# A change to a kernel

A Trainium2 kernel in raw Bass. Each change is traced through the code before it is run; then its result is given, and at the end why.

## The inputs

The reference program's inputs, by name, type and shape:

~~~text
x: float32 [10000, 512]
src: int32 [20000]
dst: int32 [20000]
L0_gnn_Wl0: float32 [512, 512]
L0_gnn_bl0: float32 [512]
L0_gnn_Wr0: float32 [512, 512]
L0_gnn_a0: float32 [512]
L0_gnn_Wl1: float32 [512, 512]
L0_gnn_bl1: float32 [512]
L0_gnn_Wr1: float32 [512, 512]
L0_gnn_a1: float32 [512]
L0_gnn_Wl2: float32 [512, 512]
L0_gnn_bl2: float32 [512]
L0_gnn_Wr2: float32 [512, 512]
L0_gnn_a2: float32 [512]
L0_ffn_Wr: float32 [512, 8]
L0_ffn_br: float32 [8]
L0_ffn_W1: float32 [8, 512, 64]
L0_ffn_b1: float32 [8, 64]
L0_ffn_W2: float32 [8, 64, 512]
L0_ffn_b2: float32 [8, 512]
~~~

## The kernel

This version passes the check below. Parts that the changes do not touch are left out, as marked.

~~~python
from contextlib import ExitStack
import concourse.bass as bass
from concourse import mybir
ALU = mybir.AluOpType
ACT = mybir.ActivationFunctionType
AX = mybir.AxisListType
F32 = mybir.dt.float32
F32R = mybir.dt.float32r
BF16 = mybir.dt.bfloat16
I32 = mybir.dt.int32
U32 = mybir.dt.uint32
P = 128
# ... lines 13 to 18 left out
def at(i, c, ring):
    return i * ring + c, c % ring, i + c // ring
def build(nc, x, src, dst, Wl, bl, Wr, al, Wg, bg, W1, b1, W2, b2, out):
    N, D = x.shape
    E = src.shape[0]
    X = W1.shape[0]
    F = W1.shape[2]
    C = D // P
    LAYERS = len(Wl)
    NT = -(-N // P)
# ... lines 29 to 31 left out
    PAIRS = NT // 2
    assert D == 512 and X * F == 512 and X == 8 and NT == 2 * PAIRS + 1 and ET == 4 * PAIRS + 1
    EB = ET - P
    ZERO = ET * P
    BLOCKS = [(0, P), (1, EB)]
    def uses(slot):
        return PAIRS + (slot == 0)
    y_d = nc.dram_tensor("y_rows", (NT * P, D), F32, kind="Internal").ap()
    s_d = nc.dram_tensor("sum_rows", (ET * P + 1, D), F32, kind="Internal").ap()
    b2_d = nc.dram_tensor("b2_rows", (4 * X, D), F32, kind="Internal").ap()
    with ExitStack() as ctx:
# ... lines 43 to 46 left out
        def sem(name):
            return ctx.enter_context(nc.semaphore(name))
        def sems(name, n):
            return [sem(f"{name}{k}") for k in range(n)]
        res = sb("res", [P, NT, D])
        wz_at = nc.sbuf_base
        wz = sb("wz", [P, C, D])
        rows_at = nc.sbuf_base
        rows = sb("rows", [P, RING, D])
        wy_at = rows_at + 16 * D
        outs_at = nc.sbuf_base
        outs = sb("outs", [P, 4, D])
        hw_at = nc.sbuf_base
        hw = sb("hw", [P, C, D])
        hTs_at = nc.sbuf_base
        hTs = sb("hTs", [P, 2, C, P])
        bvec_at = nc.sbuf_base
        bvec = sb("bvec", [P, D])
        acol = sb("acol", [P, 2, C])
        ident = sb("ident", [P, P])
        iota = sb("iota", [P, P])
        lists_at = nc.sbuf_base
        lists = sb("lists", [P, 2 * ET])
        nodeI = sb("nodeI", [P, NT], I32)
        rdeg = sb("rdeg", [P, NT])
        small = sb("small", [P, 9])
        ixf, half, scrap = small[:, 0:4].bitcast(I32), small[:, 4:5], small[0:1, 5:9]
        wgs = sb("wgs", [P, C, X])
        bgs = sb("bgs", [P, X])
        st = sb("st", [P, 2, 17])
        sm = sb("sm", [P, 2, 8 * X])
        LG, EX, TOP, CW, HIGH, LOW = (X * k for k in (0, 1, 2, 3, 4, 6))
        STAT, MEAN, VAR, RSTD, SHIFT, LOWEST, SUM, INV, IDX, TOPW = 0, 6, 7, 8, 9, 10, 11, 12, 13, 15
        op = sb("op", [P, 2, 8])
        LO, HI, DST, START, HEAD, BEGUN, NEXT, PREV = range(8)
        hTs0 = hTs[:, 0].rearrange("p c n -> p (c n)")
# ... lines 83 to 92 stand in the diff
        w_low = nc.alloc_sbuf_tensor_at("w_low", [P, C, D], F32R, offset=wz_at)
        w_part = nc.alloc_sbuf_tensor_at("w_part", [P, C, D], F32R, offset=outs_at)
        w_cross = nc.alloc_sbuf_tensor_at("w_cross", [P, C, D], F32R, offset=hw_at)
        x_high = nc.alloc_sbuf_tensor_at("x_high", [P, D], F32R, offset=hTs_at)
        x_low = nc.alloc_sbuf_tensor_at("x_low", [P, D], F32R, offset=bvec_at)
        x_cross = nc.alloc_sbuf_tensor_at("x_cross", [P, 2, D], F32R, offset=outs_at + 8 * D)
        lows = nc.alloc_sbuf_tensor_at("lows", [P, RING, D], F32R, offset=rows_at)
        sel = nc.alloc_sbuf_tensor_at("sel", [P, 4, P], F32R, offset=hTs_at)
        lower, ones, first = (hTs[:, 0, k, :] for k in range(3))
        onehot = hTs1.bitcast(BF16).rearrange("p (g n) -> p g n", g=4)
        mendM = hTs1[:, 0:2 * ET].rearrange("p (b t) -> p b t", b=2)
        openlo = [hTs1[:, 320:320 + P], outs[:, 3, 320:320 + P]]
        loT = outs[:, 3, 0:ET]
        hiT = outs[:, 3, ET:2 * ET]
        counts, colsum, starts, work = (outs[:, 2, 80 * k:80 * k + NT] for k in range(4))
        dstT = outs[:, 2, 320:320 + ET]
        def tmp(k, n=P):
            return res[:, NT - 8 + k // 4, (k % 4) * P:(k % 4) * P + n]
# ... lines 111 to 116 stand in the diff
        group, is_low, is_high = (tmp(-4)[0:4 * X, k:k + 1] for k in range(3))
        group = group.bitcast(I32)
        def int_rows(name, b):
            return tmp(ints[name][b]).bitcast(I32)
        def flt_rows(name, b):
            return tmp(flts[name][b])
        psT = [pb(f"psT{s}", [P, D]) for s in range(2)]
        psY = [pb(f"psY{s}", [P, D]) for s in range(2)]
        psS = [pb(f"psS{s}", [P, D]) for s in range(2)]
        psH = pb("psH", [P, D])
        psM = pb("psM", [P, D])
        def psZ(l, s):
            return (psY[s] if l == 0 else (psH, psM)[s])[:, :]
        ids_pad = sem("ids_pad")
        ids_in = sem("ids_in")
# ... lines 132 to 137 stand in the diff
        acol_in = sem("acol_in")
        high_parts = sem("high_parts")
        low_parts = sem("low_parts")
        xh_set = sem("xh_set")
        xl_set = sem("xl_set")
        xd_set = sems("xd_set", 2)
        hh_ps = sem("hh_ps")
        ll_ps = sem("ll_ps")
        neg_ps = sems("neg_ps", 2)
        neg_set = sems("neg_set", 2)
        acol_set = sem("acol_set")
        wide = sems("wide", 2)
        zero_set = sem("zero_set")
        zero_st = sem("zero_st")
        rows_set = sem("rows_set")
        lists_ps = sem("lists_ps")
        lists_set = sem("lists_set")
        plan_in = sem("plan_in")
        plan_ps = sem("plan_ps")
        plan_rp = sem("plan_rp")
        plan_hf = sem("plan_hf")
        plan_done = sem("plan_done")
        wy_in = sem("wy_in")
        wz_in = sem("wz_in")
        bvec_in = sem("bvec_in")
        avec_in = sem("avec_in")
# ... lines 164 to 166 left out
        vchain = sem("vchain")
# ... lines 168 to 171 left out
        y_ps = sems("y_ps", 2)
# ... lines 173 to 190 left out
        mend_ps = sem("mend_ps")
        mend_add = sem("mend_add")
        mend_st = sem("mend_st")
# ... lines 194 to 196 left out
        cw_set = sems("cw_set", 2)
        hg_sb = sems("hg_sb", 2)
        cw_ps = sems("cw_ps", 2)
        cw_sb = sems("cw_sb", 2)
        hT_ps = sems("hT_ps", 2)
        hT_sb = sems("hT_sb", 2)
        o_ps = sems("o_ps", 2)
# ... lines 204 to 206 left out
        def all_turns(eng, signals, rounds, step=1):
            for slot, s in enumerate(signals):
                eng.wait_ge(s, rounds * uses(slot) * step)
# ... lines 210 to 214 left out
        def each_pair(eng, step, fresh):
            for i in turns(eng, PAIRS, fresh):
                for c in range(2):
                    step(i, c)
            step(PAIRS, 0)
        def span(eng, first, last):
            if eng is nc.tensor:
                yield from range(first, last)
            else:
                with eng.Fori(first, last) as i:
                    yield i
        def each_split(eng, step):
            for c in range(2):
                step(0, c)
            for i in span(eng, 1, PAIRS - 1):
                for c in range(2):
                    step(i, c)
            for t in range(NT - 3, NT):
                step(t // 2, t % 2)
        def each_four(eng, step, fresh):
            for i in turns(eng, PAIRS, fresh):
                for c in range(4):
                    step(i, c)
            step(PAIRS, 0)
# ... lines 239 to 266 left out
        def rows_of(t, n=P):
            return slice(t * P, t * P + n) if isinstance(t, int) else bass.ds(t * P, n)
# ... lines 269 to 282 left out
        def _(sp):
            def load_w(buf, w, signal):
                sp.dma_start(buf[:, :, :], w.rearrange("(c p) n -> p c n", p=P)).then_inc(signal, 16)
            def load_row(buf, v, signal):
                sp.dma_start(buf[:, :], v.partition_broadcast(P)).then_inc(signal, 16)
            def store_y(i, c, k):
                t, s, n = at(i, c, 2)
                sp.wait_ge(y_sb[s], k * uses(s) + n + 1)
                sp.dma_start(y_d[rows_of(t)], outs[:, s, :]).then_inc(y_st[s], 16)
            sp.wait_ge(ids_pad, 2)
            for name, v in (("src", src), ("dst", dst)):
                sp.dma_start(int_rows(name, 0), v[0:P * P].rearrange("(t p) -> t p", p=P)).then_inc(ids_in, 16)
                sp.dma_start(int_rows(name, 1)[0:EB - 1], v[P * P:E - ER].rearrange("(t p) -> t p", p=P))\
                  .then_inc(ids_in, 16)
                sp.dma_start(int_rows(name, 1)[EB - 1:EB, 0:ER], v[E - ER:E].rearrange("(t p) -> t p", p=ER))\
                  .then_inc(ids_in, 16)
            load_w(wy, Wl[0], wy_in)
            for k in range(4):
                sp.dma_start(b2raw[k * X:(k + 1) * X, :], b2).then_inc(b2_in, 16)
            sp.wait_ge(zero_set, 1)
            sp.dma_start(s_d[ZERO:ZERO + 1], zeros[0:1, :]).then_inc(zero_st, 16)
            load_w(wz, Wr[0], wz_in)
            load_row(bvec, bl[0], bvec_in)
            load_row(bgs, bg, small_in)
            with nc.allow_non_contiguous_dma(reason="one slope a partition"):
                for l in range(LAYERS - 1):
                    sp.dma_start(acol[:, l, :], al[l].rearrange("(c p) -> p c", p=P)).then_inc(acol_in, 16)
# ... lines 310 to 316 stand in the diff
                    stored(sp, b, l)
                    if b == 0:
                        sp.wait_ge(seg_ps[START_SLOT[b]], (l + 1) * uses(START_SLOT[b]))
                    sp.dma_start(rows[0:r, START_SLOT[b], :], starts_d[b * P:b * P + r]).then_inc(mend_in[b], 16)
                for g in range(4):
                    sp.wait_ge(seg_ps[g], (l + 1) * uses(g))
                if l + 1 < LAYERS:
                    load_w(wy, Wl[l + 1], wy_in)
                else:
                    for e in range(X):
                        sp.dma_start(wy[:, :, e * F:(e + 1) * F], W1[e].rearrange("(c p) f -> p c f", p=P))\
# ... lines 328 to 334 stand in the diff
                        load_x(sp, 0, c, outs, var_in, 1, xe_in)
                all_turns(sp, z_sb, l + 1)
# ... lines 337 to 343 stand in the diff
                sp.wait_ge(o_sb[s], n + 1)
                sp.dma_start(out[rows_of(t, r)], kept(t, r)).then_inc(o_st[s], 16)
            for c in (2, 3):
                load_x(sp, 0, c, outs, var_in, 1, xe_in)
            for i in turns(sp, PAIRS - 2, True):
                for c in range(2):
                    load_x(sp, i, c + 4, outs, var_in, 1, xe_in)
                    store_out(i, c)
            load_x(sp, PAIRS, 0, outs, var_in, 1, xe_in)
            for c in range(4):
                store_out(PAIRS - 2, c)
            store_out(PAIRS, 0, NR)
            all_turns(sp, o_st, 1, 16)
            sp.wait_ge(zero_st, 16)
        @block.gpsimd
        def _(pool):
# ... lines 360 to 363 left out
            pool.iota(iota[:, :], pattern=[[1, P]], base=0, channel_multiplier=0,
                      allow_small_or_imprecise_dtypes=True).then_inc(const_set, 1)
            pool.memset(ident[:, :], 0.0).then_inc(const_set, 1)
# ... lines 367 to 370 left out
            pool.affine_select(out=ident[:, :], in_=ident[:, :], compare_op=ALU.not_equal, fill=1.0, base=0,
# ... lines 372 to 375 left out
            for b, r in BLOCKS:
                pool.iota(op[:, b, START:START + 1], pattern=[[0, 1]], base=b * P * P, channel_multiplier=P,
                          allow_small_or_imprecise_dtypes=True).then_inc(const_set, 1)
            pool.iota(group, pattern=[[0, 1]], base=0, channel_multiplier=1).then_inc(const_set, 1)
# ... lines 380 to 407 left out
            for l in range(LAYERS):
# ... lines 409 to 416 left out
                for b, r in BLOCKS:
# ... lines 418 to 420 left out
                    last = P * P - 1 if b == 0 else ZERO
                    pool.indirect_dma_start(out=rows[0:r, g, :], out_offset=None, in_=s_d[0:last + 1],
                                            in_offset=bass.IndirectOffsetOnAxis(ap=ixf[0:r, b:b + 1], axis=0),
                                            bounds_check=last).then_inc(mend_g[b], 16)
# ... lines 425 to 434 left out
                if l + 1 < LAYERS:
                    for t in range(NT):
                        gather_node(t // 2, t % 2, l)
            gather_node(0, 0, LAYERS - 1)
            gather_node(0, 1, LAYERS - 1)
            def scale_shift(i, c):
# ... lines 441 to 443 left out
                pool.tensor_tensor(st[:, s, SHIFT:SHIFT + 1], st[:, s, MEAN:MEAN + 1], st[:, s, RSTD:RSTD + 1],
                                   ALU.mult).then_inc(shift_in[s], 1)
            for i in range(PAIRS - 1):
                for c in range(2):
                    scale_shift(i, c)
                    gather_node(i, c + 2, LAYERS - 1, var_in)
            scale_shift(PAIRS - 1, 0)
            gather_node(PAIRS, 0, LAYERS - 1, var_in)
# ... lines 452 to 454 left out
        def _(pe):
            def transposes(dest, tile, signal=None):
                for c in range(C):
                    mm = pe.transpose(dest[:, c * P:(c + 1) * P], tile[:, c * P:(c + 1) * P], ident[:, :])
                if signal is not None:
                    mm.then_inc(signal, 1)
            def product(dest, xT, w, signal=None, last=True):
                for c in range(C):
                    mm = pe.matmul(dest, xT[:, c, :], w[:, c, :], start=(c == 0), stop=(last and c == C - 1))
                if signal is not None:
                    mm.then_inc(signal, 1)
            def turn_lists():
                pe.wait_ge(rows_set, 1)
                for b, r in BLOCKS:
                    for k, name in enumerate(("src", "lo", "hi", "head")):
                        mm = pe.transpose(psS[b][:, k * P:k * P + r], flt_rows(name, b)[0:r, :], ident[0:r, 0:r])
# ... lines 471 to 480 left out
            def y_product(i, c, k):
# ... lines 482 to 484 left out
                kept_product(psY[s][:, :], t, wy, y_ps[s])
            def y_high(i, c, k):
# ... lines 487 to 489 left out
                for q in range(C):
                    mm = pe.matmul(psY[s][:, :], x_high[:, q * P:(q + 1) * P], w_high[:, q, :],
                                   start=(q == 0), stop=False, skip_group_check=True)
                mm.then_inc(hh_ps, 1)
            def y_low(i, c, k):
                t, s, n = at(i, c, 2)
                pe.wait_ge(xl_set, (k - 1) * NT + t + 1)
                for q in range(C):
                    mm = pe.matmul(psY[s][:, :], x_low[:, q * P:(q + 1) * P], w_low[:, q, :],
                                   start=False, stop=(q == C - 1), skip_group_check=True)
                mm.then_inc(ll_ps, 1)
            def y_cross(i, c, k):
# ... lines 502 to 504 left out
                for q in range(C):
                    mm = pe.matmul(psY[s][:, :], x_cross[:, s, q * P:(q + 1) * P], w_cross[:, q, :],
                                   start=False, stop=(q == C - 1), skip_group_check=True)
                mm.then_inc(y_ps[s], 1)
            def count(i, c, start=False):
                t, g, n = at(i, c, 4)
                pe.wait_ge(oh_set[g], 2 * (n + 1))
                pe.matmul(psH[:, 0:NT], onehot[:, g, 0:P], onehot[:, g, P:P + NT], start=start, stop=True,
# ... lines 513 to 533 left out
            def dense(k):
# ... lines 535 to 538 left out
                def tile(i, c):
                    first = isinstance(i, int) and i + c == 0
                    last = isinstance(i, int) and 2 * i + c + 1 == NT
# ... lines 542 to 544 left out
                    if not (first or last):
# ... lines 546 to 552 left out
            def plan_counts():
# ... lines 554 to 557 left out
                for b, r in BLOCKS:
                    mm = pe.transpose(psH[:, (1 + b) * P:(1 + b) * P + r], openlo[b][0:r, :], ident[0:r, 0:r])
                mm.then_inc(plan_ps, 1)
            def plan_heads():
                pe.wait_ge(plan_rp, 1)
                for b, r in BLOCKS:
                    mm = pe.matmul(psS[b][0:r, 0:NT], openlo[b][:, 0:r], starts, start=True, stop=True)
# ... lines 565 to 577 left out
            def segment_sum(i, c, l):
# ... lines 579 to 585 left out
                pe.matmul(psS[g % 2][:, :], sel[:, g, :], highs[:, g, :], start=True, stop=False)
                pe.matmul(psS[g % 2][:, :], sel[:, g, :], lows[:, t % RING, :], start=False, stop=True)\
                  .then_inc(seg_ps[g], 1)
            pe.wait_ge(const_set, 10)
            for l in range(LAYERS):
# ... lines 591 to 616 left out
                for b, r in BLOCKS:
                    for kb, kr in BLOCKS[b:]:
                        pe.wait_ge(mend_in[kb], 16 * (l + 1))
                        mm = pe.matmul(psS[b][0:r, :], mendM[0:kr, kb, b * P:b * P + r],
                                       rows[0:kr, START_SLOT[kb], :], start=(kb == b), stop=(kb == 1))
                    mm.then_inc(mend_ps, 1)
                for node in late[2:]:
                    z_product(*node, l)
            def x_turn(i, c):
                t, s, n = at(i, c, 2)
                pe.wait_ge(xn_ready[s], LAYERS * uses(s) + n + 1)
                pe.wait_ge(xT_sb[s], n)
                transposes(psT[s], rows[:, 2 + s, :], xT_ps[s])
            def router(i, c, first=False):
                t, s, n = at(i, c, 2)
                pe.wait_ge(xT_sb[s], n + 1)
                _, so, no = at(i, c - 1, 2)
                if not first:
                    pe.wait_ge(lg_sb[so], no + 1)
                product(psM[:, 0:X], xTs[:, s], wgs, lg_ps[s])
# ... lines 637 to 643 stand in the diff
                pe.wait_ge(hg_sb[s], n + 1)
                if not first:
                    pe.wait_ge(hT_sb[so], no + 1)
                    pe.wait_ge(cw_sb[so], no + 1)
                transposes(psS[0], outs[:, 2 + s, :], hT_ps[s])
                pe.wait_ge(cw_set[s], n + 1)
                pe.transpose(psS[1][0:4 * X, 0:P], sm[:, s, HIGH:HIGH + 4 * X], ident[:, :])\
                  .then_inc(cw_ps[s], 1)
            def down(i, c, first=False):
                t, s, n = at(i, c, 2)
                _, so, no = at(i, c - 1, 2)
                if not first:
                    pe.wait_ge(o_sb[so], no + 1)
# ... lines 657 to 668 stand in the diff
            pe.wait_ge(b2_back, 16)
            for i in turns(pe, PAIRS - 1, True):
                for c in (1, 2):
                    start = isinstance(i, int) and c == 1
                    x_turn(i, c + 1)
                    router(i, c)
                    hidden_turn(i, c - 1, start)
                    up(i, c)
                    down(i, c - 1, start)
            x_turn(PAIRS - 1, 2)
            for c in (1, 2):
                router(PAIRS - 1, c)
                hidden_turn(PAIRS - 1, c - 1)
                up(PAIRS - 1, c)
                down(PAIRS - 1, c - 1)
# ... lines 684 to 686 left out
        def _(act):
            def copy(o, i_, signal):
                act.activation(o, i_, ACT.Copy).then_inc(signal, 1)
            def keep_xT(i, c, k):
                t, s, n = at(i, c, 2)
                act.wait_ge(xT_ps[s], k * uses(s) + n + 1)
                if k == 0:
                    copy(kept(t), psT[s][:, :], xT_kept[s])
                    return
                act.activation(psS[s][:, :], psT[s][:, :], ACT.Relu, scale=-1.0).then_inc(neg_ps[s], 1)
                act.wait_ge(neg_ps[s], (k - 1) * uses(s) + n + 1)
                for q in range(C):
                    x_ = act.activation(part(t, q), psS[s][:, q * P:(q + 1) * P], ACT.Copy,
                                        scale=acol[:, k - 1, q:q + 1])
                x_.then_inc(neg_set[s], 1)
            def widen(i, c, k):
                t, s, n = at(i, c, 2)
                act.wait_ge(ll_ps, (k - 1) * NT + t + 1)
                act.activation(psY[s][:, :], psY[s][:, :], ACT.Copy, scale=1.0 + 1.0 / STEP).then_inc(wide[s], 1)
            def take_y(i, c, k):
                t, s, n = at(i, c, 2)
                act.wait_ge(y_ps[s], k * uses(s) + n + 1)
                act.wait_ge(y_st[s], 16 * (k * uses(s) + n))
                copy(outs[:, s, :], psY[s][:, :], y_sb[s])
            def high(i, c, l):
# ... lines 712 to 714 left out
                copy(highs[:, g, :], rows[:, t % RING, :], hi_set[g])
            def take_sums(i, c, l):
# ... lines 717 to 719 left out
                copy(outs[:, g, :], psS[g % 2][:, :], seg_sb[g])
            def load_z(l):
                act.dma_start(wz[:, :, :], Wr[l].rearrange("(c p) n -> p c n", p=P)).then_inc(wz_in, 16)
                all_turns(act, xd_set, l)
                act.dma_start(bvec[:, :], bl[l].partition_broadcast(P)).then_inc(bvec_in, 16)
            def store_sums(i, c, l):
                t, g, n = at(i, c, 4)
                act.wait_ge(seg_sb[g], l * uses(g) + n + 1)
                act.dma_start(s_d[rows_of(t)], outs[:, g, :]).then_inc(seg_st[g], 16)
            act.wait_ge(acol_set, 1)
            for l in range(LAYERS):
# ... lines 731 to 755 left out
                if l == 0:
                    take_y(PAIRS, 0, l)
                    act.wait_ge(b2_st, 16)
                all_turns(act, y_ps, l + 1)
# ... lines 760 to 770 left out
            def take_xT(i, c):
                t, s, n = at(i, c, 2)
                act.wait_ge(xT_ps[s], LAYERS * uses(s) + n + 1)
                act.wait_ge(y_ps[s], LAYERS * uses(s) + n)
                copy(xTs[:, s].rearrange("p c n -> p (c n)"), psT[s][:, :], xT_sb[s])
            def exps(i, c):
                t, s, n = at(i, c, 2)
                act.wait_ge(lg_sb[s], n + 1)
                act.activation(sm[:, s, EX:EX + X], sm[:, s, LG:LG + X], ACT.Exp, scale=-1.0,
                               bias=st[:, s, LOWEST:LOWEST + 1], accum_out=st[:, s, SUM:SUM + 1])\
                   .then_inc(p_sb[s], 1)
            def norm(i, c):
                t, s, n = at(i, c, 2)
                act.wait_ge(shift_in[s], n + 1)
                act.activation(rows[:, 2 + s, :], kept(t), ACT.Identity, scale=st[:, s, RSTD:RSTD + 1],
                               bias=st[:, s, SHIFT:SHIFT + 1]).then_inc(xn_ready[s], 1)
            def take_hT(i, c):
                t, s, n = at(i, c, 2)
                act.wait_ge(o_ps[s], n)
# ... lines 790 to 796 stand in the diff
            take_xT(0, 0)
            norm(0, 1)
            exps(0, 0)
            take_xT(0, 1)
# ... lines 801 to 815 stand in the diff
            done = [0]
            def link(ins):
                done[0] += 1
                ins.then_inc(vchain, 1)
                dve.wait_ge(vchain, done[0])
            def linker(tile, per):
                k = [0]
                base = done[0]
                def one(ins):
                    k[0] += 1
                    ins.then_inc(vchain, 1)
                    dve.wait_ge(vchain, tile * per + (base + k[0]))
                    assert k[0] <= per
                return one
            def copy(o, i_):
                return dve.tensor_copy(o, i_)
# ... lines 832 to 842 left out
            def set_heads():
# ... lines 844 to 854 left out
                for b, r in BLOCKS:
# ... lines 856 to 858 left out
                    dve.tensor_tensor(val[0:r, 1:P], val[0:r, 1:P], iota[0:r, 1:P], ALU.mult).then_inc(vchain, 1)
                done[0] += 6
                dve.wait_ge(vchain, done[0])
                for b, r in BLOCKS:
                    val = flt_rows("val", b)
                    link(dve.tensor_tensor_scan(flt_rows("head", b)[0:r], val[0:r], val[0:r], 0.0,
                                                ALU.max, ALU.max))
                dve.sem_inc(rows_set, 1)
            def take_lists():
                dve.wait_ge(lists_ps, 2)
                for b, r in BLOCKS:
                    for k, table in enumerate((srcT[:, :], loT, hiT, headT[:, :])):
                        dve.tensor_copy(table[:, b * P:b * P + r], psS[b][:, k * P:k * P + r]).then_inc(vchain, 1)
                done[0] += 8
                dve.wait_ge(vchain, done[0])
                dve.sem_inc(lists_set, 1)
            def split_b2():
                dve.wait_ge(b2_in, 64)
                link(dve.tensor_scalar(group, group, 3, 1, ALU.arith_shift_right, ALU.bitwise_and))
                link(copy(is_low, group))
                link(dve.tensor_scalar(is_high, is_low, -1.0, 1.0, ALU.mult, ALU.add))
# ... lines 880 to 886 stand in the diff
                carry(0)
                one(dve.bn_stats(st[:, s, STAT:STAT + 6], node_rows))
                carry(1)
                one(dve.bn_aggr(st[:, s, MEAN:MEAN + 2], st[:, s, STAT:STAT + 6]))
                variance(s)
            def variance(s):
                var = st[:, s, VAR:VAR + 1]
                dve.tensor_scalar(var, var, EPS, None, ALU.add).then_inc(var_in[s], 1)
            def norm_x(i, c, one=None):
                t, s, n = at(i, c, 2)
                dve.wait_ge(x_in[s], 16 * (n + 1))
                moments(s, rows[:, s, :], one or linker(t, 2))
            def norm_x_end(i, c):
                t, s, n = at(i, c, 2)
                dve.wait_ge(xT_ps[s], n)
                dve.wait_ge(rstd_in[s], n + 1)
                dve.tensor_scalar(rows[:, 2 + s, :], rows[:, s, :], st[:, s, MEAN:MEAN + 1],
                                  st[:, s, RSTD:RSTD + 1], ALU.subtract, ALU.mult).then_inc(xn_ready[s], 1)
            def one_hot(i, c):
                t, g, n = at(i, c, 4)
                dve.wait_ge(oh_used[g], n)
                dve.tensor_scalar(onehot[:, g, 0:P], iota[:, :], col(loT, t), None, ALU.is_equal)\
                   .then_inc(oh_set[g], 1)
                dve.tensor_scalar(onehot[:, g, P:P + NT], iota[:, 0:NT], col(hiT, t), None, ALU.is_equal)\
                   .then_inc(oh_set[g], 1)
            norm_x(0, 0, link)
            split_dst()
            norm_x_end(0, 0)
            dve.wait_ge(acol_in, 16 * (LAYERS - 1))
            dve.tensor_scalar(acol[:, :, :], acol[:, :, :], -1.0, None, ALU.mult).then_inc(acol_set, 1)
            set_heads()
            norm_x(0, 1, link)
# ... lines 919 to 922 left out
            norm_x(0, 2, link)
# ... lines 924 to 934 left out
            def make_plan():
                for g in range(4):
                    dve.wait_ge(oh_used[g], uses(g))
                link(copy(counts, psH[:, 0:NT]))
                link(dve.tensor_scalar(rdeg[:, :], counts, 1.0, None, ALU.max))
                link(dve.reciprocal(rdeg[:, :], rdeg[:, :]))
                link(dve.scalar_tensor_tensor(dstT, hiT, float(P), loT, ALU.mult, ALU.add))
                for b, r in BLOCKS:
                    link(dve.tensor_scalar(openlo[b][0:r, :], iota[0:r, :], op[0:r, b, LO:LO + 1], None,
# ... lines 944 to 946 left out
                link(copy(colsum, psM[:, P:P + NT]))
                link(dve.tensor_tensor_scan(work, ones[:, 0:NT], colsum, 0.0, ALU.mult, ALU.add))
                link(dve.tensor_tensor(work, work, colsum, ALU.subtract))
                link(dve.tensor_tensor(starts, work, psM[:, 0:NT], ALU.add))
                for b, r in BLOCKS:
                    link(copy(openlo[b][:, 0:r], psH[:, (1 + b) * P:(1 + b) * P + r]))
                dve.sem_inc(plan_rp, 1)
                link(dve.tensor_scalar(work, counts, 0.0, None, ALU.is_gt))
                link(dve.scalar_tensor_tensor(work, starts, float(-ZERO), work, ALU.add, ALU.mult))
                link(dve.tensor_scalar(nodeI[:, :], work, float(ZERO), None, ALU.add))
                dve.wait_ge(plan_hf, 1)
                for b, r in BLOCKS:
                    def o(k):
                        return op[0:r, b, k:k + 1]
                    link(dve.scalar_tensor_tensor(work[0:r], iota[0:r, 0:NT], o(HI), psS[b][0:r, 0:NT],
                                                  ALU.is_equal, ALU.mult))
                    link(dve.tensor_reduce(o(HEAD), work[0:r], AX.X, ALU.add))
                    link(dve.tensor_tensor(o(BEGUN), o(HEAD), o(START), ALU.is_lt))
                    link(dve.tensor_scalar(o(PREV), o(START), float(-P), None, ALU.add))
                    link(dve.scalar_tensor_tensor(o(NEXT), o(HEAD), o(PREV), o(BEGUN), ALU.is_ge, ALU.mult))
                    link(copy(ixf[0:r, b:b + 1], o(HEAD)))
                    link(dve.scalar_tensor_tensor(o(NEXT), o(HEAD), float(-FAR), o(NEXT), ALU.add, ALU.mult))
                    link(dve.tensor_scalar(ixf[0:r, 2 + b:3 + b], o(NEXT), float(FAR), None, ALU.add))
                    link(dve.tensor_scalar(mendM[0:r, b, :], psM[0:r, 2 * P:2 * P + ET], o(DST), o(BEGUN),
                                           ALU.is_equal, ALU.mult))
                dve.sem_inc(plan_done, 1)
            def take_z(i, c, l):
                t, s, n = at(i, c, 2)
                dve.wait_ge(z_ps[s], l * uses(s) + n + 1)
                dve.tensor_tensor(kept(t), psZ(l, s), bvec[:, :], ALU.add).then_inc(z_sb[s], 1)
            def select(i, c, l):
                t, g, n = at(i, c, 4)
                dve.wait_ge(seg_ps[g], l * uses(g) + n)
                dve.tensor_scalar(sel[:, g, :], iota[:, :], col(headT, t), None, ALU.is_equal)\
                   .then_inc(sel_set[g], 1)
            def low(i, c, l):
                t, g, n = at(i, c, 4)
                dve.wait_ge(hi_set[g], l * uses(g) + n + 1)
                dve.tensor_tensor(lows[:, t % RING, :], rows[:, t % RING, :], highs[:, g, :].bitcast(F32), ALU.subtract)\
                   .then_inc(lo_set[g], 1)
            def next_x(i, c, k):
# ... lines 988 to 990 left out
                dve.scalar_tensor_tensor(rows[:, 2 + s, :], rows[:, s, :], col(rdeg, t), kept(t), ALU.mult, ALU.add)\
                   .then_inc(xn_ready[s], 1)
            def bend(i, c, k):
                t, s, n = at(i, c, 2)
                dve.wait_ge(neg_set[s], (k - 1) * uses(s) + n + 1)
                dve.scalar_tensor_tensor(kept(t), psT[s][:, :], 0.0, kept(t), ALU.max, ALU.add).then_inc(xT_kept[s], 1)
            def split_x(i, c, k):
# ... lines 998 to 1001 left out
                dve.tensor_scalar(x_high[:, :], kept(t), UNDER, None, ALU.mult).then_inc(xh_set, 1)
# ... lines 1003 to 1010 left out
                dve.tensor_tensor(x_low[:, :], kept(t), x_high[:, :].bitcast(F32), ALU.subtract).then_inc(xl_set, 1)
                dve.wait_ge(xl_set, used + 1)
                dve.wait_ge(y_ps[s], k * uses(s) + n)
                dve.scalar_tensor_tensor(x_cross[:, s, :], x_low[:, :].bitcast(F32), -(1.0 + STEP), kept(t),
                                         ALU.mult, ALU.add)\
# ... lines 1016 to 1023 left out
            def split_high(l):
# ... lines 1025 to 1028 left out
                each_row(lambda q: dve.tensor_scalar(w_cross[:, q, :], wy[:, q, :], UNDER, None, ALU.mult))
                each_row(lambda q: dve.tensor_tensor(w_part[:, q, :], wy[:, q, :], row(w_cross, q), ALU.subtract))
            def split_cross():
                each_row(lambda q: dve.tensor_tensor(w_high[:, q, :], wy[:, q, :], row(w_part, q), ALU.subtract))
                dve.sem_inc(high_parts, 1)
                each_row(lambda q: dve.scalar_tensor_tensor(w_cross[:, q, :], row(w_cross, q), -1.0 / STEP,
                                                            row(w_part, q), ALU.mult, ALU.add))
            def split_low(l):
                all_turns(dve, z_ps, l + 1)
                each_row(lambda q: dve.tensor_scalar(w_low[:, q, :], row(w_part, q), STEP, None, ALU.mult))
                dve.sem_inc(low_parts, 1)
            for l in range(LAYERS):
                if l == 0:
                    make_plan()
                dve.wait_ge(bvec_in, 16 * (l + 1))
# ... lines 1044 to 1059 left out
                if l + 1 < LAYERS:
                    split_high(l)
                take_z(*late[1], l)
                for b, r in BLOCKS:
                    g = MEND_SLOT[b]
                    dve.wait_ge(mend_g[b], 16 * (l + 1))
                    dve.wait_ge(mend_ps, 2 * l + b + 1)
                    dve.tensor_tensor(rows[0:r, g, :], rows[0:r, g, :], psS[b][0:r, :], ALU.add)\
                       .then_inc(mend_add, 1)
                take_z(*late[2], l)
                if l + 1 < LAYERS:
                    split_cross()
                for node in late[3:]:
                    take_z(*node, l)
                if l + 1 < LAYERS:
                    split_low(l)
                all_turns(dve, z_sb, l + 1)
                if l + 1 < LAYERS:
                    next_x(0, 0, l + 1)
                    next_x(0, 1, l + 1)
# ... lines 1080 to 1085 stand in the diff
                t, s, n = at(i, c, 2)
                ta, _, na = at(i, c + 2, 2)
                a, v, q = rows[:, s, :], rows[:, 2 + s, :], outs[:, s, :]
                def stat(k, size=1):
                    return st[:, s, k:k + size]
                def gate(k, size=X):
                    return sm[:, s, k:k + size]
                if own:
                    dve.wait_ge(lg_ps[s], n + 1)
                    k_lg = step(dve.scalar_tensor_tensor(gate(LG), psM[:, 0:X], -1.0, bgs[:, :],
                                                         ALU.mult, ALU.subtract))
                if ahead:
                    dve.wait_ge(node_in[s], 16 * ((LAYERS - 1) * uses(s) + na + 1))
                    k_a = step(dve.scalar_tensor_tensor(a, a, col(rdeg, ta), kept(ta), ALU.mult, ALU.add))
                if own:
                    after(k_lg)
                    dve.tensor_reduce(stat(LOWEST), gate(LG), AX.X, ALU.min).then_inc(lg_sb[s], 1)
                if ahead:
                    after(k_a)
                    dve.wait_ge(xT_ps[s], LAYERS * uses(s) + na)
                    step(dve.scalar_tensor_tensor(v, a, 0.0, avec[:, :], ALU.min, ALU.mult))
                    dve.wait_ge(xe_in[s], 16 * (na + 1))
                    k_q = step(dve.scalar_tensor_tensor(q, a, 0.0, q, ALU.max, ALU.add))
                if own:
                    dve.wait_ge(p_sb[s], n + 1)
                    step(dve.reciprocal(stat(INV), stat(SUM)))
                    carry(0)
                    k_top = step(dve.max(gate(TOP), gate(EX)))
                if ahead:
                    after(k_q)
                    k_x = step(dve.tensor_tensor(kept(ta), q, v, ALU.add))
                if own:
                    after(k_top)
                    step(dve.tensor_scalar(stat(TOPW, 2), sm[:, s, TOP:TOP + 2], stat(INV), None, ALU.mult))
                    carry(1)
                    k_idx = step(dve.max_index(smi[:, :], gate(TOP), gate(EX)))
                if ahead:
                    after(k_x)
                    carry(2)
                    k_bn = step(dve.bn_stats(stat(STAT, 6), kept(ta)))
                if own:
                    after(k_idx)
                    k_cast = step(dve.tensor_copy(stat(IDX, 2), smi[:, 0:2]))
                if ahead:
                    after(k_bn)
                    carry(3)
                    k_var = step(dve.bn_aggr(stat(MEAN, 2), stat(STAT, 6)))
                if own:
                    after(k_cast)
                    step(dve.tensor_scalar(gate(LG), iota[:, 0:X], stat(IDX), stat(TOPW), ALU.is_equal, ALU.mult))
                    k_one = step(dve.tensor_scalar(gate(EX), iota[:, 0:X], stat(IDX + 1), stat(TOPW + 1),
                                                   ALU.is_equal, ALU.mult))
                if ahead:
                    after(k_var)
                    dve.tensor_scalar(stat(MEAN), stat(MEAN), -1.0, None, ALU.mult)
# ... lines 1141 to 1160 stand in the diff
                t, s, n = at(i, c, 2)
                dve.wait_ge(o_ps[s], n + 1)
                dve.tensor_tensor(kept(t), psH[:, :], kept(t), ALU.add).then_inc(o_sb[s], 1)
            def numbered(turn, per, base):
                made = [0]
                def step(ins):
                    made[0] += 1
                    assert made[0] <= per
                    ins.then_inc(vchain, 1)
                    return made[0]
# ... lines 1171 to 1181 stand in the diff
            for i in turns(dve, PAIRS - 1, True):
                for c in (1, 2):
                    experts(i, c, numbered(2 * i + (c - 1), AHEAD + OWN, done[0]))
                    finish(i, c - 1)
            done[0] += 2 * (PAIRS - 1) * (AHEAD + OWN)
            for c in (1, 2):
                experts(PAIRS - 1, c, numbered(c - 1, OWN, done[0]), ahead=False)
                finish(PAIRS - 1, c - 1)
            finish(PAIRS, 0)
_INS = ["x", "src", "dst"] + [f"L0_gnn_{k}{l}" for l in range(3) for k in ("Wl", "bl", "Wr", "a")] \
    + [f"L0_ffn_{k}" for k in ("Wr", "br", "W1", "b1", "W2", "b2")]
def kernel(**inputs):
    import numpy as _np
    import concourse.bacc as _bacc
    from concourse import mybir as _mybir
# ... lines 1197 to 1205 left out
    build(nc, aps["x"], aps["src"], aps["dst"], gnn["Wl"], gnn["bl"], gnn["Wr"], gnn["a"],
          *(aps[f"L0_ffn_{k}"] for k in ("Wr", "br", "W1", "b1", "W2", "b2")), out)
    r = _run(nc, [arrays], core_ids=[0])
    return r.results[0]["out_rows"]
~~~

## The check

Each version is built for the chip and then run in the instruction-level simulator with its race detector on. The run must end, and the outputs must be finite and agree with the reference within bounds. A version can fail by a data race, a semaphore race, a deadlock, NaN or inf, wrong values, a read of memory that it has not written, or a refusal by the build. The simulator fills memory that was never written with NaN and refuses most reads of bytes that still belong to an earlier tile.

## Change 1, to the kernel above

~~~diff
--- before.py
+++ after.py
@@ -83,10 +83,11 @@
         hTs1 = hTs[:, 1].rearrange("p c n -> p (c n)")
         srcT = lists[:, 0:ET].bitcast(I32)
         headT = lists[:, ET:2 * ET]
-        cwT = nc.alloc_sbuf_tensor_at("cwT", [4 * X, 2, P], F32R, offset=lists_at)
+        cwT = nc.alloc_sbuf_tensor_at("cwT", [4 * X + 2, 2, P], F32R, offset=lists_at)
         highs = nc.alloc_sbuf_tensor_at("highs", [P, 4, D], F32R, offset=hw_at)
         xTs = nc.alloc_sbuf_tensor_at("xTs", [P, 2, C, P], F32, offset=hw_at)
-        b2s = nc.alloc_sbuf_tensor_at("b2s", [4 * X, D], F32R, offset=hw_at + 8 * D)
+        b2all = nc.alloc_sbuf_tensor_at("b2s", [4 * X + 2, D], F32R, offset=hw_at + 8 * D)
+        b2s = b2all[0:4 * X, :]
         avec = nc.alloc_sbuf_tensor_at("avec", [P, D], F32, offset=hw_at + 12 * D)
         wy = nc.alloc_sbuf_tensor_at("wy", [P, C, D], F32, offset=wy_at)
         w_high = nc.alloc_sbuf_tensor_at("w_high", [P, C, D], F32R, offset=wy_at)
@@ -111,6 +112,9 @@
         ints = {"src": (0, 1), "dst": (2, 3), "lo": (4, 5), "hi": (6, 7)}
         flts = {"src": (8, 9), "lo": (10, 11), "hi": (12, 13), "head": (14, 15), "dst": (16, 17), "val": (18, 19)}
         smi = lists[:, 2 * P:2 * P + 8].bitcast(U32)
+        two = slice(4 * X, 4 * X + 2)
+        pair, b1s = cwT[two, 0, :], b2all[two, :]
+        b1raw, b1high = outs[two, 2, :], outs[two, 3, :]
         zeros = tmp(24, D)
         b2raw = tmp(20, D)[0:4 * X]
         b2high = tmp(28, D)[0:4 * X]
@@ -132,6 +136,8 @@
         const_set = sem("const_set")
         small_in = sem("small_in")
         b2_in = sem("b2_in")
+        b1_in = sem("b1_in")
+        b1_set = sem("b1_set")
         b2_set = sem("b2_set")
         b2_st = sem("b2_st")
         b2_back = sem("b2_back")
@@ -310,7 +316,7 @@
             sp.dma_start(wgs[:, :, :], Wg.rearrange("(c p) n -> p c n", p=P)).then_inc(small_in, 16)
             each_pair(sp, lambda i, c: store_y(i, c, 0), True)
             sp.wait_ge(b2_set, 1)
-            sp.dma_start(b2_d, b2s[:, :].bitcast(F32)).then_inc(b2_st, 16)
+            sp.dma_start(b2_d, b2s.bitcast(F32)).then_inc(b2_st, 16)
             for l in range(LAYERS):
                 starts_d = s_d[0:ET * P].rearrange("(t p) d -> t p d", p=P)[:, 0, :]
                 for b, r in BLOCKS:
@@ -328,7 +334,7 @@
                           .then_inc(wy_in, 16)
                     load_row(avec, al[l], avec_in)
                     sp.wait_ge(b2_st, 16)
-                    sp.dma_start(b2s[:, :].bitcast(F32), b2_d).then_inc(b2_back, 16)
+                    sp.dma_start(b2s.bitcast(F32), b2_d).then_inc(b2_back, 16)
                 if l + 1 == LAYERS:
                     sp.wait_ge(mend_st, 32 * LAYERS)
                     for c in range(2):
@@ -337,7 +343,8 @@
                 if l + 1 < LAYERS:
                     each_pair(sp, lambda i, c: store_y(i, c, l + 1), True)
                 else:
-                    load_row(bvec, b1.rearrange("e f -> (e f)"), bvec_in)
+                    for k in range(2):
+                        sp.dma_start(b1raw[k:k + 1, :], b1.rearrange("e f -> (e f)").unsqueeze(0)).then_inc(b1_in, 16)
                     load_w(wz, W2.rearrange("e f d -> (e f) d"), wz_in)
             def store_out(i, c, r=P):
                 t, s, n = at(i, c, 2)
@@ -637,7 +644,8 @@
             def up(i, c):
                 t, s, n = at(i, c, 2)
                 pe.wait_ge(hg_sb[s], n)
-                product(psY[s][:, :], xTs[:, s], wy, y_ps[s])
+                product(psY[s][:, :], xTs[:, s], wy, last=False)
+                pe.matmul(psY[s][:, :], pair, b1s, start=False, stop=True).then_inc(y_ps[s], 1)
             def hidden_turn(i, c, first=False):
                 t, s, n = at(i, c, 2)
                 _, so, no = at(i, c - 1, 2)
@@ -657,12 +665,13 @@
                 pe.wait_ge(hT_sb[s], n + 1)
                 product(psH[:, :], hTs[:, s], wz, last=False)
                 pe.wait_ge(cw_sb[s], n + 1)
-                pe.matmul(psH[:, :], cwT[:, s, :], b2s[:, :], start=False, stop=True).then_inc(o_ps[s], 1)
+                pe.matmul(psH[:, :], cwT[0:4 * X, s, :], b2s, start=False, stop=True).then_inc(o_ps[s], 1)
             pe.wait_ge(small_in, 32)
             x_turn(0, 0)
             all_turns(pe, z_sb, LAYERS)
             router(0, 0, True)
             pe.wait_ge(wy_in, 16 * (LAYERS + X))
+            pe.wait_ge(b1_set, 2)
             up(0, 0)
             x_turn(0, 1)
             pe.wait_ge(wz_in, 16 * (LAYERS + 1))
@@ -790,7 +799,16 @@
                 act.wait_ge(hT_ps[s], n + 1)
                 copy(hTs[:, s].rearrange("p c n -> p (c n)"), psS[0][:, :], hT_sb[s])
                 act.wait_ge(cw_ps[s], n + 1)
-                copy(cwT[:, s, :], psS[1][0:4 * X, 0:P], cw_sb[s])
+                copy(cwT[0:4 * X, s, :], psS[1][0:4 * X, 0:P], cw_sb[s])
+            def gated(i, c):
+                t, s, n = at(i, c, 2)
+                act.wait_ge(y_ps[s], LAYERS * uses(s) + n + 1)
+                act.wait_ge(cw_set[s], n + 1)
+                act.wait_ge(hT_ps[s], n)
+                for e in range(X):
+                    g_ = act.activation(outs[:, 2 + s, e * F:(e + 1) * F], psY[s][:, e * F:(e + 1) * F], ACT.Relu,
+                                        scale=sm[:, s, CW + e:CW + e + 1])
+                g_.then_inc(hg_sb[s], 1)
             all_turns(act, z_ps, LAYERS)
             act.wait_ge(mend_ps, 2 * LAYERS)
             norm(0, 0)
@@ -801,15 +819,19 @@
             norm(0, 2)
             for i in turns(act, PAIRS - 1, True):
                 for c in (1, 2):
+                    gated(i, c - 1)
                     take_xT(i, c + 1)
                     exps(i, c)
                     take_hT(i, c - 1)
                     norm(i, c + 2)
+            gated(PAIRS - 1, 0)
             take_xT(PAIRS - 1, 2)
             exps(PAIRS - 1, 1)
             take_hT(PAIRS - 1, 0)
+            gated(PAIRS - 1, 1)
             exps(PAIRS, 0)
             take_hT(PAIRS - 1, 1)
+            gated(PAIRS, 0)
             take_hT(PAIRS, 0)
         @block.vector
         def _(dve):
@@ -880,7 +902,14 @@
                 link(copy(b2high.bitcast(F32R), b2raw))
                 link(dve.tensor_tensor(b2raw, b2raw, b2high, ALU.subtract))
                 link(dve.tensor_scalar(b2raw, b2raw, is_low, None, ALU.mult))
-                dve.scalar_tensor_tensor(b2s[:, :], b2high, is_high, b2raw, ALU.mult, ALU.add).then_inc(b2_set, 1)
+                dve.scalar_tensor_tensor(b2s, b2high, is_high, b2raw, ALU.mult, ALU.add).then_inc(b2_set, 1)
+            def split_b1():
+                dve.wait_ge(b1_in, 32)
+                link(copy(b1high.bitcast(F32R), b1raw))
+                link(dve.tensor_tensor(b1raw, b1raw, b1high, ALU.subtract))
+                link(dve.tensor_scalar(b1raw, b1raw, ident[two, 4 * X + 1:4 * X + 2], None, ALU.mult))
+                dve.scalar_tensor_tensor(b1s, b1high, ident[two, 4 * X:4 * X + 1], b1raw, ALU.mult, ALU.add).then_inc(b1_set, 1)
+                dve.tensor_scalar(pair, iota[two, :], 0.0, None, ALU.is_ge).then_inc(b1_set, 1)
             def carry(k):
                 dve.memset(scrap[:, k:k + 1], 0.0)
             def moments(s, node_rows, one):
@@ -1080,6 +1109,7 @@
                     bend(0, 0, l + 1)
                     each_split(dve, lambda i, c: split_x(i, c, l + 1))
                 else:
+                    split_b1()
                     dve.wait_ge(avec_in, 16)
             def experts(i, c, steps, ahead=True, own=True):
                 step, after = steps
@@ -1141,20 +1171,13 @@
                     variance(s)
                 if own:
                     after(k_one)
+                    dve.wait_ge(hg_sb[s], n)
                     k_cw = step(dve.tensor_tensor(gate(CW), gate(LG), gate(EX), ALU.add))
-                    h = outs[:, 2 + s, :]
-                    h3 = h.rearrange("p (e f) -> p e f", e=X)
-                    dve.wait_ge(y_ps[s], LAYERS * uses(s) + n + 1)
-                    dve.wait_ge(hT_ps[s], n)
-                    k_h = step(dve.tensor_tensor(h, psY[s][:, :], bvec[:, :], ALU.add))
                     high, low = (gate(k, 2 * X).rearrange("p (g e) -> p g e", g=2) for k in (HIGH, LOW))
                     twice = gate(CW).unsqueeze(1).to_broadcast([P, 2, X])
                     after(k_cw)
                     dve.wait_ge(cw_ps[s], n)
                     k_high = step(dve.tensor_copy(high.bitcast(F32R), twice))
-                    after(k_h)
-                    dve.scalar_tensor_tensor(h3, h3, 0.0, gate(CW).unsqueeze(2).to_broadcast([P, X, F]),
-                                             ALU.max, ALU.mult).then_inc(hg_sb[s], 1)
                     after(k_high)
                     dve.tensor_tensor(low, twice, high, ALU.subtract).then_inc(cw_set[s], 1)
             def finish(i, c):
@@ -1171,11 +1194,10 @@
                 def after(k):
                     dve.wait_ge(vchain, turn * per + (base + k))
                 return step, after
-            AHEAD, OWN = 6, 11
+            AHEAD, OWN = 6, 10
             for t in range(2):
                 experts(0, t - 2, numbered(t, AHEAD, done[0]), own=False)
             done[0] += 2 * AHEAD
-            dve.wait_ge(bvec_in, 16 * (LAYERS + 1))
             dve.wait_ge(small_in, 32)
             experts(0, 0, numbered(0, AHEAD + OWN, done[0]))
             done[0] += AHEAD + OWN
~~~

### Trace

**Step 1. The diff, hunk by hunk.**
- `cwT` grows to 34 partitions. `b2all` has 34, and `b2s` is its rows 0..31.
- `two` is 32..33. `pair` is `cwT[32:34, 0]`, `b1s` is `b2all[32:34]`, and `b1raw`/`b1high` are `outs[32:34, 2]` and `outs[32:34, 3]`.
- New semaphores `b1_in` and `b1_set`.
- SP: b1 goes by two DMAs into `b1raw` instead of into `bvec`.
- PE: `up` adds a K=2 matmul into `psY[s]`, and a wait on `b1_set` 2 precedes `up(0, 0)`. `down` slices `cwT` to rows 0..31.
- ACT: `gated` takes over bias-free relu and gating; it is placed once per tile.
- DVE: `split_b1` is added; the h computation leaves `experts`; `OWN` goes 11 to 10; the `bvec_in` wait goes.

**Step 2. Values of the bias pair.** `b1raw` holds b1 on partitions 32 and 33. `b1high` is its F32R rounding, and `b1raw` becomes the remainder. The multiply uses `ident[two, 33:34]`: 0 on partition 32, 1 on 33. The last op uses `ident[two, 32:33]`: 1 on 32, 0 on 33. So `b1s` is high on row 32 and low on row 33. `pair` is `iota >= 0`, with iota 0..127, so all ones. The matmul adds high + low = b1 to each row of `psY`.

**Step 3. Are the new operands legal?** All DVE operands of `split_b1` start at partition 32 in SBUF, one quadrant. The matmul has `pair` [2,128] and `b1s` [2,512], both F32R, both starting at partition 32; the output is one 2 KiB bank. The Trainium skill's TensorE page takes the row tile from the operands' SBUF start, with 32 allowed. Could it write the bank together with another row tile? The four matmuls before it use all 128 rows, row group 1 included; the following `down` writes `psH`. Mixing fp32 products and an F32R tail in one group is the form `down` has, with `last=False` keeping the group open. The DMA shapes are [1,512] against `unsqueeze(0)` of 512 elements.

**Step 4. Who owned those bytes?** `pair` covers the first 512 bytes of `lists`, which is `srcT`. `smi` begins at column 256, past both `cwT` slots (0..255). `b1s` lies in hw bytes 4096..6143; `xTs` is 0..4095 and `avec` starts at 6144. The earlier owner is `highs` slot 2. DVE writes after `mend_ps` reached 2*LAYERS; PE signals that only after `mend_in`, and SP issues those loads after `stored(sp, b, l)` for both blocks. Its body is left out, but those loads read starts from all ET tiles, which depend on the segment sums. So gathers and segment matmuls precede the write. The b2 reload touches partitions 0..31 only.

**Step 5. `outs` slots 2 and 3.** SP writes `b1raw` after the same stored waits and `all_turns(sp, z_sb, l + 1)`. The x loads use slots 0 and 1. Could `gated(0, 0)` overwrite `b1raw` early? It waits `y_ps[0] >= LAYERS*uses + 1`, and `up(0, 0)` follows `pe.wait_ge(b1_set, 2)`. Both increments follow the linked reads, or are the reading op itself. Slot 3 is held by `y_ps[1]` from the later `up(0, 1)`. Closed.

**Step 6. Start-up cycle?** SP's b1 loads need `z_sb`, which DVE finishes before `split_b1`. SP waits for nothing that DVE does after `split_b1` before issuing them. `b1_in` gets 2*16 = 32. The three `link` calls advance `done[0]`, and later `numbered` bases read it afterwards.

**Step 7. vchain counts.** Own steps: lg, reciprocal, max, TOPW, max_index, cast, LG, EX, CW, high = 10 = `OWN`. Ahead: a, v, q, x, bn_stats, bn_aggr = 6. Per turn 16, so `turn * per` matches.

**Step 8. Steady order, by tile t.** PE: x_turn(t+1), router(t), hidden(t-1), up(t), down(t-1). ACT: gated(t-1), take_xT(t+1), exps(t), take_hT(t-1), norm(t+2). DVE: experts(t), finish(t-1).
- t=1: gated(0) needs up(0) and `cw_set[0]` 1. DVE experts(0) needs exps(0), already queued earlier, and `hg_sb` 0. take_xT(2) needs norm(2), queued before. exps(1) needs router(1), which needs only xT_sb(1) and lg_sb(0). hidden(0) needs gated(0); down(0) needs take_hT(0), which follows exps(1). No cycle.
- t=2: gated(1) needs up(1), which does not wait on gated(1), and `cw_set[1]` 1. DVE experts(2) waits `hg_sb[0]` 1 from gated(0) and `cw_ps[0]` 1 from hidden(0); both are in turn 1.
- A middle t repeats this: experts(t) waits gated(t-2), issued one ACT turn earlier.
- Tail: gated on 2*PAIRS-2, 2*PAIRS-1, 2*PAIRS, each before its take_hT. Every tile is gated once.

**Step 9. Hazards of `gated`.** CW: `cw_set` is raised after `after(k_cw)`; the rewrite waits `hg_sb[s] >= n`. The increment sits on the eighth activation; the skill's PSUM page calls the ScalarE queue strict FIFO, but does that alone give completion of the first seven? The engine pages state pipelined streaming with in-order service, and `keep_xT` signals a group of four in the same way; no printed line reorders them. The eight outputs are disjoint. `psY[s]`: `up` waits `hg_sb[s] >= n`, and DVE no longer reads it. `outs[2+s]`: the wait `hT_ps[s] >= n` moved along.

**Step 10. What did DVE lose?** The waits on `y_ps` and `hT_ps` left its queue. HIGH/LOW are still guarded by `cw_ps`, `v` by `xT_ps`, LOWEST and EX by `p_sb`/`lg_sb`, and RSTD/SHIFT reuse by the `xT_ps` wait, which follows norm through x_turn. None needed the lost waits.

**Step 11. Is the algebra equal?** relu(cw*(z+b1)) equals cw*relu(z+b1) for cw >= 0. cw is a sum of one-hot times positive exp times a positive reciprocal. Column block e, 64 wide, uses CW+e. Dropping the `bvec` load leaves no printed wait for 16*(LAYERS+1).

**Step 12. Weighing.** The riskiest new access is `gated` overwriting `outs[:, 2]` where `b1raw` sat and reading CW while DVE runs ahead; `pe.wait_ge(b1_set, 2)` and `dve.wait_ge(hg_sb[s], n)` close them. A smaller risk is a builder rule on a K=2 F32R matmul at partition 32, which nothing printed forbids. The forecast is that the version passes.

Verdict before the run: it passes the check (chance of passing: 85 in 100).

### Result

The version passed the check. It also gave the right result on a Trainium2 chip.

## Why change 1 passed

A near version failed with a data race:

~~~text
RaceCondition: Single-core race (core 0)
WRITE(pair_64) without proper synchronization with prior op READ(nodeI) that updates node_in0 to 1296, but this WRITE only waited on node_in0 >= 1280.
Prior Instruction I-3030 :  PL DMACopy out=[dt.float32@rows_set:[[4096, 128], [1, 512]]] in=[dt.float32@sum_rows_set:[[512, 20097], [1, 512]], dt.int32@nodeI_set:[[79, 128], [1, 1]], R[Pool_val_20096_3028]] queue=qPoolDynamic mode=Copy oob_is_err=True cce_op=AluOpType.bypass single_packet=False ant_dge_precooked=False  update:S[node_in0]+=16
[cut]
~~~

From that version to this one (the hunks that bear on the fault; 5 others are left out):

~~~diff
--- before.py
+++ after.py
@@ -84,8 +84,9 @@
         srcT = lists[:, 0:ET].bitcast(I32)
         headT = lists[:, ET:2 * ET]
-        cwT = nc.alloc_sbuf_tensor_at("cwT", [4 * X, 2, P], F32R, offset=lists_at)
+        cwT = nc.alloc_sbuf_tensor_at("cwT", [4 * X + 2, 2, P], F32R, offset=lists_at)
         highs = nc.alloc_sbuf_tensor_at("highs", [P, 4, D], F32R, offset=hw_at)
         xTs = nc.alloc_sbuf_tensor_at("xTs", [P, 2, C, P], F32, offset=hw_at)
-        b2s = nc.alloc_sbuf_tensor_at("b2s", [4 * X, D], F32R, offset=hw_at + 8 * D)
+        b2all = nc.alloc_sbuf_tensor_at("b2s", [4 * X + 2, D], F32R, offset=hw_at + 8 * D)
+        b2s = b2all[0:4 * X, :]
         avec = nc.alloc_sbuf_tensor_at("avec", [P, D], F32, offset=hw_at + 12 * D)
         wy = nc.alloc_sbuf_tensor_at("wy", [P, C, D], F32, offset=wy_at)
@@ -112,7 +113,7 @@
         flts = {"src": (8, 9), "lo": (10, 11), "hi": (12, 13), "head": (14, 15), "dst": (16, 17), "val": (18, 19)}
         smi = lists[:, 2 * P:2 * P + 8].bitcast(U32)
-        pair = nc.alloc_sbuf_tensor_at("pair", [2, P], F32R, offset=lists_at + 4 * (2 * P + 16))
-        b1s = nc.alloc_sbuf_tensor_at("b1s", [2, D], F32R, offset=bvec_at)
-        b1raw, b1high = outs[0:2, 2, :], outs[0:2, 3, :]
+        two = slice(4 * X, 4 * X + 2)
+        pair, b1s = cwT[two, 0, :], b2all[two, :]
+        b1raw, b1high = outs[two, 2, :], outs[two, 3, :]
         zeros = tmp(24, D)
         b2raw = tmp(20, D)[0:4 * X]
@@ -902,12 +903,12 @@
                 link(dve.tensor_tensor(b2raw, b2raw, b2high, ALU.subtract))
                 link(dve.tensor_scalar(b2raw, b2raw, is_low, None, ALU.mult))
-                dve.scalar_tensor_tensor(b2s[:, :], b2high, is_high, b2raw, ALU.mult, ALU.add).then_inc(b2_set, 1)
+                dve.scalar_tensor_tensor(b2s, b2high, is_high, b2raw, ALU.mult, ALU.add).then_inc(b2_set, 1)
             def split_b1():
                 dve.wait_ge(b1_in, 32)
                 link(copy(b1high.bitcast(F32R), b1raw))
                 link(dve.tensor_tensor(b1raw, b1raw, b1high, ALU.subtract))
-                link(dve.tensor_scalar(b1raw, b1raw, ident[0:2, 1:2], None, ALU.mult))
-                dve.scalar_tensor_tensor(b1s[:, :], b1high, ident[0:2, 0:1], b1raw, ALU.mult, ALU.add).then_inc(b1_set, 1)
-                dve.tensor_scalar(pair[:, :], iota[0:2, :], 0.0, None, ALU.is_ge).then_inc(b1_set, 1)
+                link(dve.tensor_scalar(b1raw, b1raw, ident[two, 4 * X + 1:4 * X + 2], None, ALU.mult))
+                dve.scalar_tensor_tensor(b1s, b1high, ident[two, 4 * X:4 * X + 1], b1raw, ALU.mult, ALU.add).then_inc(b1_set, 1)
+                dve.tensor_scalar(pair, iota[two, :], 0.0, None, ALU.is_ge).then_inc(b1_set, 1)
             def carry(k):
                 dve.memset(scrap[:, k:k + 1], 0.0)
~~~

The fragile place is where the ones operand `pair` is put. The message gives `nodeI` 79 columns and `sum_rows` 20097 rows, so NT is 79, ET is 157 and `lists` has 314 columns. The near version put `pair` at `lists_at + 4 * (2 * P + 16)`, columns 272 to 399. By allocation order, `nodeI` comes next after `lists`, and the near version's `pair` ran past the end of `lists` over it.

The message names exactly that pair: I-3030 reads `nodeI` as gather indices and raises `node_in0` to 1296, while the write of `pair` had waited only for 1280, that is 16 * 2 * 40, two layers. The increment to 1296 is the first slot-0 gather of the last layer. Later gathers still need `nodeI`, so one more wait would not free those bytes.

Here `pair` is `cwT[two, 0, :]`: columns 0 to 127 on partitions 32 and 33, inside `srcT` (columns 0 to 156). Those edge indices are finished with. SP passes `sp.wait_ge(seg_ps[g], (l + 1) * uses(g))` for all four slots before loading b1, and `dve.wait_ge(b1_in, 32)` precedes the write. Copies into `cwT` now stop at row 32. The rule, from the code and the message: an overlay must stay within bytes whose readers are done.

The trace in hindsight. The forecast was right. Step 4 decided it: it placed `pair` in `srcT`, clear of `smi`, and asked who read those bytes before. Recounted: hw bytes 4096 to 6143 for `b1s`, 10 own and 6 ahead chain steps, 32 for `b1_in`. Step 4 leaned on `stored`, whose body is left out; the printed `seg_ps` waits carry most of that order, though the waits inside `segment_sum` are also left out. Step 12 ranked `gated` as riskiest and did not weigh how near the end of `lists` is. The result settles the doubts on the K=2 F32R matmul at partition 32 and on the single signal after eight activations, for this kernel, in the simulator and by the right result on the chip.

To carry over. When a change lays a new tensor over an old one by byte offset, add its length to the offset and compare the end with the old tensor's width. Then find the last reader of every tensor it covers, indices read by indirect DMAs included.
